# A change to a kernel

A Trainium2 kernel in Tile for eight cores. Each change is traced through the code before it is run; then its result is given, and at the end why.

## The kernel

This version passes the check below.

~~~python
import concourse.bass as bass
from concourse import mybir
F32 = mybir.dt.float32
BF = mybir.dt.bfloat16
FH = mybir.dt.float16
U32 = mybir.dt.uint32
I32 = mybir.dt.int32
ALU = mybir.AluOpType
AF = mybir.ActivationFunctionType
AX = mybir.AxisListType
C8 = ("core_a", "core_b", "hbm")
GROUPS = [list(range(8))]
BIG = 1.0e16
CAP = 384
NCH = CAP // 128
WIN = 208
LOS = (0, 48)
FORCE_DENSE = False
ORDER = ()
def input_shard_spec():
    return {"x": (C8, None), "adj": (C8, None)}
class K:
    pass
def kernel(tc, ins, outs):
    nc = tc.nc
    with (
        tc.sbuf_pool(name="cst", bufs=1) as cst,
        tc.sbuf_pool(name="wk", bufs=2) as wk,
        tc.sbuf_pool(name="wk4", bufs=4) as wk4,
        tc.tile_pool(name="ps", bufs=8, space=bass.MemoryType.PSUM) as psp,
        tc.tile_pool(name="dr", bufs=1, space=bass.MemoryType.DRAM) as dr,
    ):
        body(tc, nc, ins, outs[0], cst, wk, wk4, psp, dr)
def body(tc, nc, ins, out, cst, wk, wk4, psp, dr):
    v, s, t, g, sp = nc.vector, nc.scalar, nc.tensor, nc.gpsimd, nc.sync
    def psf():
        return psp.tile([128, 512], F32, name="psf", tag="ps")
    def psb():
        return psp.tile([128, 1024], BF, name="psb", tag="ps")
    def mm(o, l, r, first, last):
        t.matmul(o, l, r, start=first, stop=last)
    def T(name, shape, dt=BF, tag=None):
        return cst.tile(shape, dt, name=name, tag=tag or name)
    def cp(eng, o, i):
        if eng is s:
            s.copy(o, i)
        else:
            eng.tensor_copy(o, i)
    ET_ = mybir.EngineType
    plan = []
    st = {}
    def at(when, fn):
        plan.append((when, len(plan), fn))
    def run_plan():
        todo = [plan[i] for i in ORDER] if ORDER else sorted(plan, key=lambda e: (e[0], e[1]))
        plan.clear()
        with tc.manual_schedule(engines={ET_.PE, ET_.Activation, ET_.DVE}):
            for _, _, fn in todo:
                fn()
    s.preload_act_table_set("natural_log_exp_and_others")
    x0 = T("x0", [128, 2, 256])
    sp.dma_start(out=x0[:], in_=ins["x"][:, :].rearrange("(a p) c -> p a c", p=128))
    adj = T("adj", [128, 2, 2048])
    for a in range(2):
        for hf in range(2):
            sp.dma_start(
                out=adj[:, a, hf * 1024 : hf * 1024 + 1024],
                in_=ins["adj"][a * 128 : a * 128 + 128, hf * 1024 : hf * 1024 + 1024],
            )
    def load(name, shape, src, dt=BF, eng=sp):
        w = T(name, shape, dt)
        eng.dma_start(out=w[:], in_=src)
        return w
    nw = load("nw", [128, 2], ins["L0_gnn_node_w"][:, :].rearrange("(c p) o -> p (c o)", p=128))
    E = load("E", [128, 2, 256], ins["L0_gnn_edge_w"][:, :].rearrange("(c p) e -> p c e", p=128))
    fc1 = T("fc1", [128, 4, 2, 256])
    for e in range(0, 4, 2):
        sp.dma_start(out=fc1[:, e : e + 2, :, :], in_=ins["L0_ffn_fc1_w"][e : e + 2, :, :].rearrange("e (c p) i -> p e c i", p=128))
    g0b = load("g0b", [1, 256], ins["L0_gnn_bias"][:].unsqueeze(0))
    gt5 = T("gt5", [5, 256])
    sp.dma_start(out=gt5[0:4, :], in_=ins["L0_ffn_gate_w"][:, :])
    sp.dma_start(out=gt5[4:5, :], in_=ins["L0_ffn_thr_w"][:, :])
    W0 = load("W0", [128, 2, 256], ins["L0_gnn_weight"][:, :].rearrange("(c p) e -> p c e", p=128))
    fc2 = T("fc2", [128, 4, 2, 256])
    for e in range(0, 4, 2):
        sp.dma_start(out=fc2[:, e : e + 2, :, :], in_=ins["L0_ffn_fc2_w"][e : e + 2, :, :].rearrange("e (c p) o -> p e c o", p=128))
    lA = T("lA", [128, 2, 4, 32])
    lB = T("lB", [128, 256])
    v.memset(lA[:], 0.0)
    v.memset(lB[:], 0.0)
    for c in range(2):
        sp.dma_start(
            out=lA[:, c, :, 0:16],
            in_=ins["L0_ffn_lora_A"][:, c * 128 : c * 128 + 128, :].rearrange("e p r -> p e r"),
        )
    for e in range(4):
        sp.dma_start(out=lB[e * 32 : e * 32 + 16, :], in_=ins["L0_ffn_lora_B"][e, :, :])
    mx8 = load("mx8", [8, 256], ins["L1_ffn_mixer_w"][:, :])
    mxb = load("mxb", [1, 8], ins["L1_ffn_mixer_b"][:].unsqueeze(0))
    eb = load("eb", [8, 256], ins["L1_ffn_expert_biases"][:, :])
    Wk = T("Wk", [128, 2, 8, 64])
    Wv = T("Wv", [128, 2, 8, 64])
    Wq = T("Wq", [128, 2, 8, 64])
    Wo = T("Wo", [128, 4, 256])
    ew = T("ew", [128, 8, 2, 256])
    def l1_loads():
        def gated(o, i):
            first = o[0:1, 0:1, 0:1, 0:1] if len(o.shape) == 4 else o[0:1, 0:1, 0:1]
            v.memset(first, 0.0)
            sp.dma_start(out=o, in_=i)
        for w_, nm in ((Wk, "L1_gnn_Wks"), (Wv, "L1_gnn_Wvs")):
            for c in range(2):
                gated(w_[:, c, :, :], ins[nm][:, c * 128 : c * 128 + 128, :].rearrange("h p k -> p h k"))
        gated(Wo[:], ins["L1_gnn_Wo"][:, :, :].rearrange("(u w) k o -> (w k) u o", w=2))
        for c in range(2):
            gated(Wq[:, c, :, :], ins["L1_gnn_Wqs"][:, c * 128 : c * 128 + 128, :].rearrange("h p k -> p h k"))
        for k in range(0, 8, 2):
            gated(ew[:, k : k + 2, :, :], ins["L1_ffn_expert_weights"][k : k + 2, :, :].rearrange("e (c p) i -> p e c i", p=128))
    at(29.3, l1_loads)
    onesf = T("onesf", [128, 128], F32)
    onesb = T("onesb", [1, 128])
    epsc = T("epsc", [128, 1], F32)
    code = T("code", [128, 2048], FH)
    v.memset(onesf[:], 1.0)
    v.memset(epsc[:], 1e-5)
    v.memset(onesb[:], 1.0)
    identf = T("identf", [128, 128], F32)
    ident = T("ident", [128, 128])
    for q in range(4):
        g.iota(code[:, q * 512 : q * 512 + 512], pattern=[[1, 512]], base=1 + q * 512, channel_multiplier=0, allow_small_or_imprecise_dtypes=True)
        if q == 0:
            g.affine_select(identf[:], onesf[:], pattern=[[1, 128]], compare_op=ALU.is_equal, fill=0.0, base=0, channel_multiplier=-1)
    tri = T("tri", [128, 128], FH)
    nones = T("nones", [128, 32], F32)
    gc = T("gc", [128, 4], F32)
    halfm = T("halfm", [128, 2], FH)
    skc = T("skc", [128, NCH, 16], F32)
    ob64 = T("ob64", [128, 128], FH)
    dup = T("dup", [128, 4, 4, 32], FH)
    Pz = [[T(f"Pz{w}{i}", [128, 256]) for i in range(3)] for w in range(2)]
    v.memset(tri[:], 0.0)
    v.memset(nones[:], -1.0)
    v.memset(halfm[:], 0.0)
    v.memset(halfm[0:64, 0:1], 1.0)
    v.memset(halfm[64:128, 1:2], 1.0)
    for j in range(4):
        b = slice(j * 32, j * 32 + 32)
        for i, val in enumerate(((0.0, 0.0, WIN + 0.5, -1.0e6), (384.0, 128.0, 1.0e6, LOS[1] - 0.5))[j % 2]):
            v.memset(gc[b, i : i + 1], val)
    v.memset(ob64[:], 0.0)
    for j in range(2):
        v.memset(ob64[j * 64 : j * 64 + 64, j * 64 : j * 64 + 64], 1.0)
    for w in range(2):
        for i in range(3):
            if w == 0:
                v.memset(Pz[w][i][:, WIN:256], 0.0)
            else:
                v.memset(Pz[w][i][:, 0 : LOS[1]], 0.0)
    def consts1():
        for j in range(4):
            b = slice(j * 32, j * 32 + 32)
            g.affine_select(
                tri[b, b], (nones if j % 2 else onesf)[b, 0:32], pattern=[[1, 32]],
                compare_op=ALU.is_ge if j % 2 else ALU.is_gt, fill=0.0, base=0, channel_multiplier=-1,
            )
        g.iota(skc[:], pattern=[[-128, NCH], [1, 16]], base=0, channel_multiplier=-1, allow_small_or_imprecise_dtypes=True)
    ln = {}
    def ln_stats(key, xt, aa):
        for a in aa:
            st = T(f"st{key}{a}", [128, 6], F32)
            v.bn_stats(out=st[:], in_=xt[:, a, :])
            ln[key, a] = st
    def ln_stats2(key, aa):
        for a in aa:
            mv = T(f"mv{key}{a}", [128, 2], F32)
            v.bn_aggr(out=mv[:], in_=ln[key, a][:])
            rs = T(f"rs{key}{a}", [128, 1], F32)
            s.activation(rs[:], mv[:, 1:2], AF.Ln, bias=epsc[:])
            s.activation(rs[:], rs[:], AF.Exp, scale=-0.5)
            ln[key, a] = (mv, rs)
    def ln_apply(key, xt, xn, aa):
        for a in aa:
            mv, rs = ln[key, a]
            v.tensor_scalar(
                out=xn[:, a, :], in0=xt[:, a, :], scalar1=mv[:, 0:1], scalar2=rs[:],
                op0=ALU.subtract, op1=ALU.mult,
            )
    def rowsT(xn, xT, aa, eng):
        p = psb()
        n = len(aa) * 128
        for c in range(2):
            for i, a in enumerate(aa):
                o = c * n + i * 128
                t.transpose(p[:, o : o + 128], xn[:, a, c * 128 : c * 128 + 128], ident[:])
        cp(eng, xT[:, :, aa[0] * 128 : aa[0] * 128 + n], p[:, 0 : 2 * n].rearrange("p (c r) -> p c r", c=2))
    def wpiece(w_flat, srcs, b, eng, scale=None):
        p = psb()
        for i, sr in enumerate(srcs):
            t.transpose(p[:, i * 128 : i * 128 + 128], sr, ident[:])
        o = w_flat[:, b * 128 : (b + len(srcs)) * 128]
        if scale is not None and eng is s:
            s.mul(o, p[:, 0 : len(srcs) * 128], scale)
        elif scale is not None:
            v.tensor_scalar(out=o, in0=p[:, 0 : len(srcs) * 128], scalar1=scale, scalar2=None, op0=ALU.mult)
        else:
            cp(eng, o, p[:, 0 : len(srcs) * 128])
    def wt_at(when, step, name, srcs, outshape, engs=(s,), scale=None):
        w = T(name, outshape)
        axes = " ".join(f"x{i}" for i in range(len(outshape) - 1))
        flat = w[:].rearrange(f"p {axes} -> p ({axes})")
        for n, b in enumerate(range(0, len(srcs), 4)):
            at(when + n * step, lambda b=b, n=n: wpiece(flat, srcs[b : b + 4], b, engs[n % len(engs)], scale))
        return w
    xn0 = T("xn0", [128, 2, 256])
    xnT0 = T("xnT0", [128, 2, 256])
    lg = T("lg", [128, 2], F32)
    def ident_():
        v.tensor_copy(ident[:], identf[:])
    at(9.5, ident_)
    at(11.0, lambda: ln_stats(0, x0, (0, 1)))
    at(11.5, lambda: ln_stats2(0, (0, 1)))
    at(12.7, lambda: ln_apply(0, x0, xn0, (0, 1)))
    at(14.2, lambda: rowsT(xn0, xnT0, (0, 1), s))
    def logits():
        plg = psf()
        for a in range(2):
            for c in range(2):
                mm(plg[:, a : a + 1], xnT0[:, c, a * 128 : a * 128 + 128], nw[:, c : c + 1], c == 0, c == 1)
        s.copy(lg[:], plg[:, 0:2])
    at(15.0, logits)
    ag0 = dr.tile([2048, 256], BF, name="ag0")
    lgall = T("lgall", [128, 8, 2], F32)
    cand = T("cand", [128, 2, 32], FH)
    cand2 = T("cand2", [128, 2, 32], FH)
    J = T("J", [128, 2, 17], FH)
    rowsum = T("rowsum", [128, 2], F32)
    junk = T("junk", [128, 2048])
    deg = T("deg", [128, 2], F32)
    degh = T("degh", [128, 2], FH)
    off = T("off", [128, 2], F32)
    off1 = T("off1", [128, 2], F32)
    end = T("end", [128, 2], F32)
    vals = T("vals", [128, 2, 4, 512], FH, tag="UT1")
    R = T("R", [128, 2, CAP], FH)
    slot1 = code[:, 0:CAP]
    idx = [T(f"idx{a}", [128, NCH, 2], U32) for a in range(2)]
    def seg_mul(a, q, eng):
        sl = slice(q * 512, q * 512 + 512)
        eng.tensor_tensor(out=vals[:, a, q, :], in0=adj[:, a, sl], in1=code[:, sl], op=ALU.mult)
    def seg_max(a, q):
        v.max(out=cand[:, a, q * 8 : q * 8 + 8], in_=vals[:, a, q, :])
    def top16(a):
        v.max(out=J[:, a, 0:8], in_=cand[:, a, :])
    def top16b(a):
        v.match_replace(out=cand2[:, a, :], in_to_replace=J[:, a, 0:8], in_values=cand[:, a, :], imm_value=0.0)
    def top16c(a):
        v.max(out=J[:, a, 8:16], in_=cand2[:, a, :])
    def degree(a):
        has = wk.tile([128, 16], F32, name="has")
        v.tensor_scalar(out=has[:], in0=J[:, a, 0:16], scalar1=0.5, scalar2=0.0, op0=ALU.is_gt, op1=ALU.add, accum_out=deg[:, a : a + 1])
        v.tensor_copy(degh[:, a : a + 1], deg[:, a : a + 1])
    Jp = [T(f"Jp{a}", [128, 2, 17], FH) for a in range(2)]
    def slots(a):
        poff = psf()
        mm(poff[:, 0:1], tri[:], degh[:, a : a + 1], True, True)
        v.tensor_scalar(out=off[:, a : a + 1], in0=poff[:, 0:1], scalar1=gc[:, 0:1], scalar2=None, op0=ALU.add)
        v.tensor_scalar(out=off1[:, a : a + 1], in0=off[:, a : a + 1], scalar1=1.0, scalar2=None, op0=ALU.add)
        v.tensor_add(end[:, a : a + 1], off[:, a : a + 1], deg[:, a : a + 1])
        v.tensor_copy(J[:, a, 16:17], off[:, a : a + 1])
    def slots2(a):
        cl = wk.tile([128, CAP], FH, name="cl")
        v.tensor_scalar(out=cl[:], in0=slot1, scalar1=off1[:, a : a + 1], scalar2=end[:, a : a + 1], op0=ALU.max, op1=ALU.min)
        st["cl", a] = cl
        v.tensor_tensor(
            out=Jp[a][:], in0=J[:, a, :].unsqueeze(1).to_broadcast([128, 2, 17]),
            in1=halfm[:].unsqueeze(2).to_broadcast([128, 2, 17]), op=ALU.mult,
        )
    def slots3(a):
        v.tensor_tensor(out=R[:, a, :], in0=st.pop(("cl", a))[:], in1=slot1, op=ALU.is_equal)
    psl = {}
    def select(a):
        psel = psf()
        psl[a] = psel
        for c in range(NCH):
            mm(psel[:, c * 34 : c * 34 + 34], R[:, a, c * 128 : c * 128 + 128], Jp[a][:].rearrange("p h k -> p (h k)"), True, True)
    def indices(a):
        pv = psl[a][:, 0 : NCH * 34].rearrange("p (c h k) -> p c h k", c=NCH, h=2)
        oh = wk.tile([128, NCH, 2, 16], F32, name="oh")
        v.tensor_tensor(
            out=oh[:], in0=skc[:].unsqueeze(2).to_broadcast([128, NCH, 2, 16]),
            in1=pv[:, :, :, 16:17].to_broadcast([128, NCH, 2, 16]), op=ALU.add,
        )
        st["oh", a] = oh
    def indices2(a):
        pv = psl[a][:, 0 : NCH * 34].rearrange("p (c h k) -> p c h k", c=NCH, h=2)
        oh = st.pop(("oh", a))
        v.scalar_tensor_tensor(out=oh[:], in0=oh[:], scalar=0.0, in1=pv[:, :, :, 0:16], op0=ALU.is_equal, op1=ALU.mult)
        st["oh", a] = oh
    def indices3(a):
        oh = st.pop(("oh", a))
        codes = wk.tile([128, NCH, 2], F32, name="codes")
        v.tensor_reduce(out=codes[:], in_=oh[:], axis=AX.X, op=ALU.add)
        v.tensor_scalar(out=codes[:], in0=codes[:], scalar1=-1.0, scalar2=0.0, op0=ALU.add, op1=ALU.max)
        v.tensor_scalar(out=idx[a][:], in0=codes[:], scalar1=2047.0, scalar2=None, op0=ALU.min)
    for q in range(4):
        at(12.0 + q, lambda q=q: seg_mul(0, q, g if q == 3 else v))
        at(12.1 + q, lambda q=q: seg_max(0, q))
    at(15.05, lambda: seg_mul(1, 0, g))
    at(15.06, consts1)
    for q in range(1, 4):
        at(15.07 + q * 0.01, lambda q=q: seg_mul(1, q, g))
    at(16.0, lambda: top16(0))
    at(16.01, lambda: top16b(0))
    at(16.02, lambda: top16c(0))
    at(16.03, lambda: degree(0))
    at(16.8, lambda: seg_max(1, 0))
    at(17.0, lambda: slots(0))
    at(17.01, lambda: slots2(0))
    at(17.02, lambda: slots3(0))
    at(18.5, lambda: select(0))
    at(18.6, lambda: seg_max(1, 1))
    at(18.7, lambda: indices(0))
    at(18.71, lambda: indices2(0))
    at(18.72, lambda: indices3(0))
    at(20.5, lambda: seg_max(1, 2))
    at(20.6, lambda: seg_max(1, 3))
    at(20.7, lambda: top16(1))
    at(20.71, lambda: top16b(1))
    at(20.72, lambda: top16c(1))
    at(20.73, lambda: degree(1))
    at(22.0, lambda: slots(1))
    at(22.01, lambda: slots2(1))
    at(22.02, lambda: slots3(1))
    at(23.0, lambda: select(1))
    at(23.4, lambda: indices(1))
    at(23.41, lambda: indices2(1))
    at(23.42, lambda: indices3(1))
    for a in range(2):
        at(12.75 + 2.1 * a, lambda a=a: s.activation(junk[:], adj[:, a, :], AF.Copy, accum_out=rowsum[:, a : a + 1]))
    M0 = T("M0", [128, 2, 256])
    qt0 = T("qt0", [128, 2, 256])
    x0b = T("x0b", [128, 2, 256], F32)
    ET = wt_at(16.0, 1, "ET", [E[:, dc, c * 128 : c * 128 + 128] for c in range(2) for dc in range(2)], [128, 2, 256])
    def m0_():
        pm = psf()
        for dc in range(2):
            for c in range(2):
                mm(pm[:, dc * 256 : dc * 256 + 256], ET[:, c, dc * 128 : dc * 128 + 128], ET[:, c, :], c == 0, c == 1)
        s.mul(M0[:].rearrange("p c e -> p (c e)"), pm[:], -1.0)
    def qt0_():
        pq = psf()
        for ec in range(2):
            for dc in range(2):
                mm(pq[:, ec * 256 : ec * 256 + 256], M0[:, dc, ec * 128 : ec * 128 + 128], xnT0[:, dc, :], dc == 0, dc == 1)
        s.copy(qt0[:].rearrange("p c r -> p (c r)"), pq[:])
    def x0b_(a):
        if a == 0:
            st["pb"] = psf()
            mm(st["pb"][:, 0:256], onesb[:], g0b[:], True, True)
        v.tensor_tensor(out=x0b[:, a, :], in0=x0[:, a, :], in1=st["pb"][:, 0:256], op=ALU.add)
    at(17.5, m0_)
    at(18.0, qt0_)
    at(29.1, lambda: x0b_(0))
    at(29.11, lambda: x0b_(1))
    nd = {}
    na = T("na", [128, 2], F32)
    def node1():
        m1 = wk.tile([128, 1], F32, name="m1")
        v.reduce_max(out=m1[:], in_=lgall[:].rearrange("p r a -> p (r a)"), axis=AX.X)
        pt = psf()
        t.transpose(pt[0:1, 0:128], m1[:], identf[:])
        nd["pt"] = pt
    def node2():
        m2 = wk.tile([1, 1], F32, name="m2")
        v.tensor_reduce(out=m2[:], in_=nd["pt"][0:1, 0:128], axis=AX.X, op=ALU.max, negate=True)
        pt2 = psf()
        mm(pt2[:, 0:1], onesf[0:1, :], m2[:], True, True)
        nd["pt2"] = pt2
    def node3():
        nmax = wk.tile([128, 1], F32, name="nmax")
        v.tensor_copy(nmax[:], nd["pt2"][:, 0:1])
        ex = wk.tile([128, 16], F32, name="ex")
        es = wk.tile([128, 1], F32, name="es")
        s.activation(ex[:], lgall[:].rearrange("p r a -> p (r a)"), AF.Exp, bias=nmax[:], accum_out=es[:])
        s.activation(na[:], lg[:], AF.Exp, bias=nmax[:])
        pt3 = psf()
        mm(pt3[:, 0:1], onesf[:], es[:], True, True)
        nd["pt3"] = pt3
    def node4():
        rt = wk.tile([128, 1], F32, name="rt")
        v.reciprocal(rt[:], nd["pt3"][:, 0:1])
        v.tensor_scalar(out=na[:], in0=na[:], scalar1=rt[:], scalar2=None, op0=ALU.mult)
    at(27.35, node1)
    at(27.55, node2)
    at(27.9, node3)
    at(28.6, node4)
    selfc = T("selfc", [128, 2], F32)
    selfn = T("selfn", [128, 2], F32)
    spos = T("spos", [128, 2], F32)
    flag = T("flag", [128, 1], I32)
    nf = T("nf", [128, 1], F32)
    offw = T("offw", [128, 2, 3], F32)
    offwh = T("offwh", [128, 2, 3], FH)
    ck = {}
    def selfcode():
        pv = nc.vector.partition_id()
        for a in range(2):
            sj = wk.tile([128, 128], F32, name="sj")
            v.tensor_tensor_reduce(
                out=sj[:], in0=identf[:], in1=code[:, bass.ds(pv * 256 + a * 128, 128)], scale=1.0, scalar=0.0,
                op0=ALU.mult, op1=ALU.add, accum_out=selfc[:, a : a + 1],
            )
    def windows():
        v.tensor_scalar(out=offw[:, :, 0], in0=off[:], scalar1=gc[:, 1:2], scalar2=1.0, op0=ALU.subtract, op1=ALU.add)
        v.tensor_scalar(out=offw[:, :, 1], in0=end[:], scalar1=gc[:, 1:2], scalar2=None, op0=ALU.subtract)
    def selfinfo(a):
        if True:
            has = wk.tile([128, 16], F32, name="has2")
            v.tensor_scalar(out=has[:], in0=J[:, a, 0:16], scalar1=selfc[:, a : a + 1], scalar2=0.0, op0=ALU.is_equal, op1=ALU.add, accum_out=selfn[:, a : a + 1])
            has = wk.tile([128, 16], F32, name="has3")
            v.tensor_scalar(out=has[:], in0=J[:, a, 0:16], scalar1=selfc[:, a : a + 1], scalar2=0.0, op0=ALU.is_gt, op1=ALU.add, accum_out=spos[:, a : a + 1])
    def rowinfo():
        v.tensor_add(offw[:, :, 2], offw[:, :, 0], spos[:])
        v.tensor_copy(offwh[:], offw[:])
        ptot = psf()
        mm(ptot[:, 0:2], ob64[:], degh[:], True, True)
        pd = psf()
        for j in range(4):
            mm(pd[:, j * 6 : j * 6 + 6], dup[:, j, :, :].rearrange("p w m -> p (w m)"), offwh[:].rearrange("p a k -> p (a k)"), True, True)
        ck["tot"], ck["pd"] = ptot, pd
    def complete():
        bad = wk.tile([128, 10], F32, name="bad")
        v.tensor_tensor(out=bad[:, 0:2], in0=rowsum[:], in1=deg[:], op=ALU.not_equal)
        v.tensor_scalar(out=bad[:, 2:4], in0=selfn[:], scalar1=1.0, scalar2=None, op0=ALU.not_equal)
        v.tensor_scalar(out=bad[:, 4:6], in0=offw[:, :, 1], scalar1=gc[:, 2:3], scalar2=None, op0=ALU.is_gt)
        v.tensor_scalar(out=bad[:, 6:8], in0=offw[:, :, 0], scalar1=1.0, scalar2=gc[:, 3:4], op0=ALU.subtract, op1=ALU.is_lt)
        ck["badv"] = bad
    def complete2():
        bad = ck["badv"]
        v.tensor_scalar(out=bad[:, 8:10], in0=ck["tot"][:, 0:2], scalar1=CAP + 0.5, scalar2=None, op0=ALU.is_gt)
        nbad = wk.tile([128, 1], F32, name="nbad")
        v.tensor_reduce(out=nbad[:], in_=bad[:], axis=AX.X, op=ALU.add)
        pbad = psf()
        mm(pbad[:, 0:1], onesf[:], nbad[:], True, True)
        ck["bad"] = pbad
    def flags():
        v.tensor_scalar(out=flag[:], in0=ck["bad"][:, 0:1], scalar1=0.0, scalar2=None, op0=ALU.is_gt)
        if FORCE_DENSE:
            v.memset(flag[:], 1)
        v.tensor_scalar(out=nf[:], in0=flag[:], scalar1=-1.0, scalar2=1.0, op0=ALU.mult, op1=ALU.add)
    maskA = T("maskA", [128, 2, 256])
    maskD = [[T(f"maskD{ti}{w}", [128, WIN]) for w in range(2)] for ti in range(4)]
    dsc = T("dsc", [128, 4, 2, 3], F32)
    def mask0(a):
        cl = wk.tile([128, 256], FH, name="cl0")
        v.tensor_scalar(out=cl[:], in0=code[:, 0:256], scalar1=offw[:, a, 0:1], scalar2=offw[:, a, 1:2], op0=ALU.max, op1=ALU.min)
        st["cl0", a] = cl
    def mask0b(a):
        cl = st.pop(("cl0", a))
        ne = wk.tile([128, 256], FH, name="ne0")
        v.tensor_tensor(out=ne[:], in0=cl[:], in1=code[:, 0:256], op=ALU.not_equal)
        v.tensor_scalar(out=maskA[:, a, :], in0=ne[:], scalar1=BIG, scalar2=None, op0=ALU.mult)
    def mask1v(ti, w):
        a, j = ti // 2, (ti % 2) * 2 + w
        sl = code[:, LOS[w] : LOS[w] + WIN]
        cl = wk.tile([128, WIN], FH, name="cl1v")
        v.tensor_scalar(out=cl[:], in0=sl, scalar1=dsc[:, j, a, 0:1], scalar2=dsc[:, j, a, 1:2], op0=ALU.max, op1=ALU.min)
        sb = wk.tile([128, WIN], BF, name="sb1v")
        v.tensor_scalar(out=sb[:], in0=sl, scalar1=dsc[:, j, a, 2:3], scalar2=-0.01, op0=ALU.is_equal, op1=ALU.mult)
        st["m1", ti, w] = (cl, sb)
    def mask1w(ti, w):
        sl = code[:, LOS[w] : LOS[w] + WIN]
        cl, sb = st.pop(("m1", ti, w))
        ne = wk.tile([128, WIN], BF, name="ne1v")
        v.tensor_tensor(out=ne[:], in0=cl[:], in1=sl, op=ALU.not_equal)
        v.scalar_tensor_tensor(out=maskD[ti][w][:], in0=ne[:], scalar=BIG, in1=sb[:], op0=ALU.mult, op1=ALU.add)
    def mask1(ti, w):
        a, j = ti // 2, (ti % 2) * 2 + w
        sl = code[:, LOS[w] : LOS[w] + WIN]
        md = maskD[ti][w]
        cl = wk.tile([128, WIN], FH, name="cl1")
        g.tensor_scalar(out=cl[:], in0=sl, scalar1=dsc[:, j, a, 0:1], scalar2=dsc[:, j, a, 1:2], op0=ALU.max, op1=ALU.min)
        dd = wk.tile([128, WIN], FH, name="dd1")
        g.tensor_tensor(out=dd[:], in0=cl[:], in1=sl, op=ALU.subtract)
        g.tensor_tensor(out=dd[:], in0=dd[:], in1=dd[:], op=ALU.mult)
        eq = wk.tile([128, WIN], BF, name="eq1")
        g.tensor_scalar(out=eq[:], in0=dd[:], scalar1=0.5, scalar2=BIG, op0=ALU.is_gt, op1=ALU.mult)
        sb = wk.tile([128, WIN], BF, name="sb1")
        g.tensor_scalar(out=sb[:], in0=sl, scalar1=dsc[:, j, a, 2:3], scalar2=-0.01, op0=ALU.is_equal, op1=ALU.mult)
        g.tensor_tensor(out=md[:], in0=eq[:], in1=sb[:], op=ALU.add)
    at(22.9, selfcode)
    at(27.4, windows)
    at(27.6, lambda: mask0(0))
    at(27.61, lambda: mask0b(0))
    at(28.0, lambda: selfinfo(0))
    at(28.01, lambda: selfinfo(1))
    at(28.02, rowinfo)
    at(28.4, complete)
    at(28.41, complete2)
    at(28.9, flags)
    at(29.2, lambda: v.tensor_copy(dsc[:].rearrange("p j a k -> p (j a k)"), ck["pd"][:, 0:24]))
    at(30.4, lambda: mask0(1))
    at(30.41, lambda: mask0b(1))
    at(21.9, lambda: v.tensor_copy(dup[:], identf[:].rearrange("p (j m) -> p j m", j=4).unsqueeze(2).to_broadcast([128, 4, 4, 32])))
    gwT = T("gwT", [128, 2, 8])
    mwT = T("mwT", [128, 2, 8])
    BFm = T("BFm", [128, 256])
    def gates():
        p = psb()
        for c in range(2):
            t.transpose(p[:, c * 8 : c * 8 + 5], gt5[:, c * 128 : c * 128 + 128], ident[0:5, 0:5])
        s.copy(gwT[:, :, 0:5], p[:, 0:16].rearrange("p (c k) -> p c k", c=2)[:, :, 0:5])
    def mixers():
        p = psb()
        for c in range(2):
            t.transpose(p[:, c * 8 : c * 8 + 8], mx8[:, c * 128 : c * 128 + 128], ident[0:8, 0:8])
        s.copy(mwT[:].rearrange("p c k -> p (c k)"), p[:, 0:16])
    def bfm():
        pbf = psf()
        for e in range(4):
            for oc in range(2):
                mm(pbf[e * 32 : e * 32 + 32, 0:256], BT[:, oc, e * 32 : e * 32 + 32], fc2T[:, oc, e, :], oc == 0, oc == 1)
        s.copy(BFm[:], pbf[:, 0:256])
    at(19.9, gates)
    at(49.2, mixers)
    fc1T = wt_at(18.7, 0.75, "fc1T", [fc1[:, e, hc, ic * 128 : ic * 128 + 128] for e in range(4) for ic in range(2) for hc in range(2)], [128, 4, 2, 256])
    fc2T = wt_at(23.5, 0.8, "fc2T", [fc2[:, e, dc, oc * 128 : oc * 128 + 128] for oc in range(2) for e in range(4) for dc in range(2)], [128, 2, 4, 256])
    BT = wt_at(27.45, 1, "BT", [lB[:, oc * 128 : oc * 128 + 128] for oc in range(2)], [128, 2, 128])
    at(37.5, bfm)
    WkT = wt_at(37.2, 0.5, "WkT", [Wk[:, dc, 2 * u : 2 * u + 2, :].rearrange("p h k -> p (h k)") for u in range(4) for dc in range(2)], [128, 4, 256], scale=-0.125)
    WvT = wt_at(44.3, 2.2, "WvT", [Wv[:, dc, 2 * u : 2 * u + 2, :].rearrange("p h k -> p (h k)") for u in range(4) for dc in range(2)], [128, 4, 256])
    Wvo = T("Wvo", [128, 2, 8, 256])
    def wvo(h, eng):
        u, rows = h // 2, slice((h % 2) * 64, (h % 2) * 64 + 64)
        p = psf()
        for dc in range(2):
            mm(p[:, dc * 256 : dc * 256 + 256], WvT[rows, u, dc * 128 : dc * 128 + 128], Wo[rows, u, :], True, True)
        cp(eng, Wvo[:, :, h, :], p[:].rearrange("p (c o) -> p c o", c=2))
    def exchange0():
        with tc.collective(replica_groups=GROUPS, shared_outs=[ag0[:], lgall[:]], sems=2) as cc:
            r0, r1 = cc.sems
            i0 = cc.remote_dma_broadcast_einops(
                ag0[:].rearrange("(r a p) c -> r a p c", r=8, p=128), xn0[:], remote_sem=r0, repeat="R p a c -> S R a p c"
            )
            i1 = cc.remote_dma_broadcast_einops(lgall[:], lg[:], remote_sem=r1, repeat="R p a -> S p R a")
            cc.wait_inc(r0, i0, acquire=[ag0[:]])
            cc.wait_inc(r1, i1, acquire=[lgall[:]])
    def gather(name, src, a, hf, gs):
        gt = T(f"{name}{a}{hf}", [128, NCH, 256], tag=f"gat{a * 2 + hf}")
        for c in range(NCH):
            g.indirect_dma_start(
                out=gt[:, c, :], out_offset=None, in_=src,
                in_offset=bass.IndirectOffsetOnAxis(ap=idx[a][:, c, hf : hf + 1], axis=0),
            )
        gs[a * 2 + hf] = gt
    g0 = {}
    at(15.2, exchange0)
    at(20.4, lambda: [gather("ga", ag0[:], 0, hf, g0) for hf in range(2)])
    at(24.8, lambda: [gather("ga", ag0[:], 1, hf, g0) for hf in range(2)])
    def dense(lvl, src, qt):
        nh = 1 if lvl == 0 else 8
        with tc.sbuf_pool(name=f"dn{lvl}", bufs=1) as dn:
            xr = dn.tile([128, 16, 256], BF, name="xr")
            sp.dma_start(out=xr[:], in_=src[:].rearrange("(j p) c -> p j c", p=128))
            xT = dn.tile([128, 2, 2048], BF, name="xT")
            for j in range(0, 16, 4):
                p = psb()
                for c in range(2):
                    for jj in range(4):
                        o = c * 512 + jj * 128
                        t.transpose(p[:, o : o + 128], xr[:, j + jj, c * 128 : c * 128 + 128], ident[:])
                for c in range(2):
                    v.tensor_copy(xT[:, c, j * 128 : j * 128 + 512], p[:, c * 512 : c * 512 + 512])
            mk = dn.tile([128, 2048], BF, name="mk")
            sm = dn.tile([128, 2048], F32, name="dsm")
            P = dn.tile([128, 2048], BF, name="dP")
            mn4 = dn.tile([128, 4], F32, name="mn4")
            mn = dn.tile([128, 1], F32, name="dmn")
            rsum = dn.tile([128, 1], F32, name="drs")
            for a in range(2):
                if lvl == 0:
                    v.tensor_scalar(out=mk[:], in0=adj[:, a, :], scalar1=0.0, scalar2=BIG, op0=ALU.is_le, op1=ALU.mult)
                else:
                    ey = dn.tile([128, 2048], BF, name="ey", tag="ep")
                    v.tensor_scalar(out=ey[:], in0=code[:], scalar1=selfc[:, a : a + 1], scalar2=None, op0=ALU.is_equal)
                    v.tensor_tensor(out=mk[:], in0=adj[:, a, :], in1=ey[:], op=ALU.max)
                    v.tensor_scalar(out=mk[:], in0=mk[:], scalar1=-BIG, scalar2=BIG, op0=ALU.mult, op1=ALU.add)
                    v.tensor_scalar(out=ey[:], in0=ey[:], scalar1=-0.01, scalar2=None, op0=ALU.mult)
                    v.tensor_tensor(out=mk[:], in0=mk[:], in1=ey[:], op=ALU.add)
                UTd = dn.tile([128, nh, 2, 128], BF, name="UTd")
                for h in range(nh):
                    lq = dn.tile([128, 2, 128], BF, name="lq")
                    for ec in range(2):
                        i = qt(a, h, ec)
                        o = lq[:, ec, :]
                        if lvl:
                            o = o.rearrange("p (w r) -> p w r", w=4)
                        v.tensor_copy(o, i)
                    for b in range(4):
                        ps = psf()
                        for ec in range(2):
                            mm(ps[:], lq[:, ec, :], xT[:, ec, b * 512 : b * 512 + 512], ec == 0, ec == 1)
                        v.tensor_tensor_reduce(
                            out=sm[:, b * 512 : b * 512 + 512], in0=ps[:], in1=mk[:, b * 512 : b * 512 + 512], scale=1.0, scalar=3.0e38,
                            op0=ALU.add, op1=ALU.min, accum_out=mn4[:, b : b + 1],
                        )
                    v.tensor_reduce(out=mn[:], in_=mn4[:], axis=AX.X, op=ALU.min)
                    s.activation(P[:], sm[:], AF.Exp, bias=mn[:], scale=-1.0, accum_out=rsum[:])
                    v.reciprocal(rsum[:], rsum[:])
                    v.tensor_scalar(out=P[:], in0=P[:], scalar1=rsum[:], scalar2=None, op0=ALU.mult)
                    if lvl == 0:
                        v.tensor_tensor(out=P[:], in0=P[:], in1=adj[:, a, :], op=ALU.mult)
                    PT = dn.tile([128, 16, 128], BF, name="dPT", tag="ep")
                    for j in range(0, 16, 8):
                        p = psb()
                        for jj in range(8):
                            t.transpose(p[:, jj * 128 : jj * 128 + 128], P[:, (j + jj) * 128 : (j + jj) * 128 + 128], ident[:])
                        s.copy(PT[:, j : j + 8, :].rearrange("p j r -> p (j r)"), p[:])
                    pu = psf()
                    for dc in range(2):
                        for j in range(16):
                            mm(pu[:, dc * 128 : dc * 128 + 128], xr[:, j, dc * 128 : dc * 128 + 128], PT[:, j, :], j == 0, j == 15)
                    v.tensor_copy(UTd[:, h, :, :], pu[:, 0:256].rearrange("p (c r) -> p c r", c=2))
                po = psf()
                for h in range(nh):
                    for dc in range(2):
                        mm(po[:, 0:256], UTd[:, h, dc, :], W0[:, dc, :] if lvl == 0 else Wvo[:, dc, h, :], h == 0 and dc == 0, h == nh - 1 and dc == 1)
                if lvl == 0:
                    v.scalar_tensor_tensor(out=x0b[:, a, :], in0=po[:, 0:256], scalar=na[:, a : a + 1], in1=x0b[:, a, :], op0=ALU.mult, op1=ALU.add)
                else:
                    v.tensor_tensor(out=x2[:, a, :], in0=x2[:, a, :], in1=po[:, 0:256], op=ALU.add)
    regs = {}
    def fallback0():
        regs["rv"] = nc.values_load(flag[0:1, 0:1], min_val=0, max_val=1)
        with tc.If(regs["rv"] > 0):
            dense(0, ag0, lambda a, h, ec: qt0[:, ec, a * 128 : a * 128 + 128])
    def fallback1():
        with tc.If(regs["rv"] > 0):
            dense(1, ag1, lambda a, h, ec: qt1[:, ec, 4 * a : 4 * a + 4, h, :])
    at(32.4, fallback0)
    at(61.0, fallback1)
    x1 = T("x1", [128, 2, 256], F32)
    x2 = T("x2", [128, 2, 256], F32)
    xts = {}
    def make_xt(key, gs, ti, eng):
        p = psb()
        for c in range(NCH):
            for ec in range(2):
                o = ec * CAP + c * 128
                t.transpose(p[:, o : o + 128], gs[ti][:, c, ec * 128 : ec * 128 + 128], ident[:])
        xt = wk4.tile([128, 2, CAP], BF, name="xt")
        cp(eng, xt[:].rearrange("p c r -> p (c r)"), p[:, 0 : 2 * CAP])
        xts[key, ti] = xt
    def soft_min(key, ps, mask, n):
        sm = wk4.tile([128, 256], F32, name="sm")
        mn = wk4.tile([128, 1], F32, name="mn")
        v.tensor_tensor_reduce(out=sm[:, 0:n], in0=ps, in1=mask, scale=1.0, scalar=3.0e38, op0=ALU.add, op1=ALU.min, accum_out=mn[:])
        pe = wk4.tile([128, 256], BF, name="pe")
        rsum = wk4.tile([128, 1], F32, name="rsum")
        s.activation(pe[:, 0:n], sm[:, 0:n], AF.Exp, bias=mn[:], scale=-1.0, accum_out=rsum[:])
        st[key] = (pe, rsum)
    def soft_inv(key):
        ri = wk4.tile([128, 1], F32, name="ri")
        v.reciprocal(ri[:], st[key][1][:])
        st["ri", key] = ri
    def soft_norm(key, out, n):
        if ("ri", key) not in st:
            soft_inv(key)
        pe, rsum = st.pop(key)
        ri = st.pop(("ri", key))
        v.tensor_scalar(out=out, in0=pe[:, 0:n], scalar1=ri[:], scalar2=None, op0=ALU.mult)
    def a0_scores(a):
        ps = psf()
        for j in range(4):
            for ec in range(2):
                r = a * 128 + j * 32
                w = j % 2
                mm(ps[j * 32 : j * 32 + 32, 0:256], qt0[:, ec, r : r + 32], xts[0, a * 2 + j // 2][:, ec, w * 128 : w * 128 + 256], ec == 0, ec == 1)
        soft_min((0, a), ps[:, 0:256], maskA[:, a, :], 256)
    def a0_norm(a):
        P = wk.tile([128, 256], BF, name="P0")
        soft_norm((0, a), P[:], 256)
        st["P0", a] = P
    def a0_T(a):
        P = st.pop(("P0", a))
        p = psb()
        for c in range(2):
            t.transpose(p[:, c * 128 : c * 128 + 128], P[:, c * 128 : c * 128 + 128], ident[:])
        PT = wk.tile([128, 2, 128], BF, name="PT0")
        v.tensor_copy(PT[:].rearrange("p c r -> p (c r)"), p[:, 0:256])
        st["PT0", a] = PT
    def a0_U(a):
        PT = st.pop(("PT0", a))
        pu = psf()
        for j in range(4):
            w = j % 2
            for dc in range(2):
                o = dc * 128 + j * 32
                for c in range(2):
                    mm(pu[:, o : o + 32], g0[a * 2 + j // 2][:, w + c, dc * 128 : dc * 128 + 128], PT[:, c, j * 32 : j * 32 + 32], c == 0, c == 1)
        UT = wk.tile([128, 2, 128], BF, name="UT0")
        s.activation(UT[:].rearrange("p c r -> p (c r)"), pu[:, 0:256], AF.Copy, scale=nf[:])
        st["UT0", a] = UT
    def a0_out(a):
        UT = st.pop(("UT0", a))
        po = psf()
        for dc in range(2):
            mm(po[:, 0:256], UT[:, dc, :], W0[:, dc, :], dc == 0, dc == 1)
        v.scalar_tensor_tensor(out=x1[:, a, :], in0=po[:, 0:256], scalar=na[:, a : a + 1], in1=x0b[:, a, :], op0=ALU.mult, op1=ALU.add)
    xn1 = T("xn1", [128, 2, 256])
    xnT1 = T("xnT1", [128, 2, 256])
    hT = T("hT", [128, 4, 2, 256], tag="fc2")
    wg = T("wg", [128, 2, 4], F32)
    def gating1(a):
        pg = psf()
        st["pg", a] = pg
        for c in range(2):
            mm(pg[:, 0:5], xnT1[:, c, a * 128 : a * 128 + 128], gwT[:, c, 0:5], c == 0, c == 1)
    def gating2(a):
        pg = st.pop(("pg", a))
        gm = wk.tile([128, 1], F32, name="gm")
        v.tensor_reduce(out=gm[:], in_=pg[:, 0:4], axis=AX.X, op=ALU.max)
        t5 = wk.tile([128, 5], F32, name="t5")
        v.tensor_scalar(out=t5[:, 4:5], in0=pg[:, 4:5], scalar1=-1.0, scalar2=None, op0=ALU.mult)
        v.tensor_scalar(out=t5[:, 0:4], in0=pg[:, 0:4], scalar1=gm[:], scalar2=None, op0=ALU.subtract)
        s.activation(t5[:], t5[:], AF.Exp)
        st["t5", a] = t5
    def gating3(a):
        t5 = st.pop(("t5", a))
        den = wk.tile([128, 2], F32, name="den")
        v.tensor_reduce(out=den[:, 0:1], in_=t5[:, 0:4], axis=AX.X, op=ALU.add)
        v.tensor_scalar(out=den[:, 1:2], in0=t5[:, 4:5], scalar1=4.0, scalar2=4.0, op0=ALU.mult, op1=ALU.add)
        v.reciprocal(den[:], den[:])
        st["t5d", a] = (t5, den)
    def gating4(a):
        t5, den = st.pop(("t5d", a))
        wgt = wk.tile([128, 4], F32, name="wgt")
        v.tensor_scalar(out=wgt[:], in0=t5[:, 0:4], scalar1=den[:, 0:1], scalar2=den[:, 1:2], op0=ALU.mult, op1=ALU.subtract)
        ws = wk.tile([128, 1], F32, name="ws")
        v.tensor_scalar(out=wgt[:], in0=wgt[:], scalar1=0.0, scalar2=0.0, op0=ALU.max, op1=ALU.add, accum_out=ws[:])
        st["wgt", a] = (wgt, ws)
    def gating5(a):
        wgt, ws = st.pop(("wgt", a))
        v.scalar_tensor_tensor(out=ws[:], in0=ws[:], scalar=0.0, in1=ws[:], op0=ALU.is_equal, op1=ALU.add)
        v.reciprocal(ws[:], ws[:])
        v.tensor_scalar(out=wg[:, a, :], in0=wgt[:], scalar1=ws[:], scalar2=None, op0=ALU.mult)
    def hidden(a, e2):
        ph = psf()
        for e in range(2):
            for hc in range(2):
                o = (e * 2 + hc) * 128
                for ic in range(2):
                    mm(ph[:, o : o + 128], fc1T[:, e2 * 2 + e, ic, hc * 128 : hc * 128 + 128], xnT1[:, ic, a * 128 : a * 128 + 128], ic == 0, ic == 1)
        o = hT[:, e2 * 2 : e2 * 2 + 2, :, a * 128 : a * 128 + 128].rearrange("p e c r -> p (e c) r")
        i = ph[:].rearrange("p (u r) -> p u r", u=4)
        s.activation(o, i, AF.Relu)
    def lora(a):
        plo = psf()
        for e in range(4):
            for hc in range(2):
                mm(plo[:, e * 32 : e * 32 + 32], hT[:, e, hc, a * 128 : a * 128 + 128], lA[:, hc, e, :], hc == 0, hc == 1)
        low = wk.tile([128, 4, 32], BF, name="low")
        v.tensor_tensor(
            out=low[:], in0=plo[:, 0:128].rearrange("p (e r) -> p e r", r=32),
            in1=wg[:, a, :].unsqueeze(2).to_broadcast([128, 4, 32]), op=ALU.mult,
        )
        st["low", a] = low
    def lora2(a):
        low = st.pop(("low", a))
        p = psb()
        t.transpose(p[:, 0:128], low[:].rearrange("p e r -> p (e r)"), ident[:])
        loT = wk.tile([128, 128], BF, name="loT")
        s.copy(loT[:], p[:, 0:128])
        st["loT", a] = loT
    def lora3(a):
        loT = st.pop(("loT", a))
        pf = psf()
        mm(pf[:, 0:256], loT[:], BFm[:], True, True)
        v.tensor_tensor(out=x2[:, a, :], in0=x1[:, a, :], in1=pf[:, 0:256], op=ALU.add)
    xn2 = T("xn2", [128, 2, 256])
    xnT2 = T("xnT2", [128, 2, 256])
    S0 = 30.9
    for a in range(2):
        b = S0 + 5.8 * a
        at(b - 3.9, lambda a=a: make_xt(0, g0, a * 2, s))
        at(b - 1.0, lambda a=a: make_xt(0, g0, a * 2 + 1, s))
        at(b, lambda a=a: a0_scores(a))
        at(b + 2.2, lambda a=a: a0_norm(a))
        at(b + 2.6, lambda a=a: a0_T(a))
        at(b + 3.4, lambda a=a: a0_U(a))
        at(b + 4.2, lambda a=a: a0_out(a))
        at(b + 5.5, lambda a=a: ln_stats(1, x1, (a,)))
        at(b + 5.8, lambda a=a: ln_stats2(1, (a,)))
        at(b + 6.9, lambda a=a: ln_apply(1, x1, xn1, (a,)))
        at(b + 7.3, lambda a=a: rowsT(xn1, xnT1, (a,), s))
        at(b + 8.3, lambda a=a: gating1(a))
        at(b + 8.4, lambda a=a: hidden(a, 0))
        at(b + 9.0, lambda a=a: gating2(a))
        at(b + 9.3, lambda a=a: hidden(a, 1))
        at(b + 9.7, lambda a=a: gating3(a))
        at(b + 9.9, lambda a=a: gating4(a))
        at(b + 10.2, lambda a=a: gating5(a))
        at(b + 10.9, lambda a=a: lora(a))
        at(b + 12.2, lambda a=a: lora2(a))
        at(b + 12.8, lambda a=a: lora3(a))
        at(b + 13.7, lambda a=a: ln_stats(2, x2, (a,)))
        at(b + 13.9, lambda a=a: ln_stats2(2, (a,)))
        at(b + 15.0, lambda a=a: ln_apply(2, x2, xn2, (a,)))
        at(b + 15.4, lambda a=a: rowsT(xn2, xnT2, (a,), s))
    for h in range(8):
        at(53.2 + 0.8 * h, lambda h=h: wvo(h, s if h % 2 else v))
    for i in range(8):
        ti, w = i // 2, i % 2
        if i < 5:
            at(S0 + (3.9, 7.35, 17.0, 21.2, 22.4)[i], lambda ti=ti, w=w: mask1v(ti, w))
            at(S0 + (3.9, 7.35, 17.0, 21.2, 22.4)[i] + 0.01, lambda ti=ti, w=w: mask1w(ti, w))
        else:
            at(S0, lambda ti=ti, w=w: mask1(ti, w))
    ag1 = dr.tile([2048, 256], BF, name="ag1")
    def exchange1():
        with tc.collective(replica_groups=GROUPS, shared_outs=[ag1[:]], sems=2) as cc:
            agv = ag1[:].rearrange("(r a p) c -> r a p c", r=8, p=128)
            incs = []
            for a in range(2):
                incs.append(cc.remote_dma_broadcast_einops(agv[:, a, :, :], xn2[:, a, :], remote_sem=cc.sems[a], repeat="R p c -> S R p c"))
            for a in range(2):
                cc.wait_inc(cc.sems[a], incs[a], acquire=[ag1[:]])
    qT = T("qT", [128, 4, 256])
    qt1 = T("qt1", [128, 2, 8, 8, 32])
    g1 = {}
    def q_(a, u2):
        p = psf()
        for u in range(2):
            for dc in range(2):
                mm(p[:, u * 128 : u * 128 + 128], Wq[:, dc, 4 * u2 + 2 * u : 4 * u2 + 2 * u + 2, :].rearrange("p h k -> p (h k)"), xnT2[:, dc, a * 128 : a * 128 + 128], dc == 0, dc == 1)
        cp(s if u2 else v, qT[:, 2 * u2 : 2 * u2 + 2, a * 128 : a * 128 + 128], p[:, 0:256].rearrange("p (u r) -> p u r", u=2))
    def qt_(a, h):
        u, rows = h // 2, slice((h % 2) * 64, (h % 2) * 64 + 64)
        p = psf()
        for ec in range(2):
            mm(p[:, ec * 128 : ec * 128 + 128], WkT[rows, u, ec * 128 : ec * 128 + 128], qT[rows, u, a * 128 : a * 128 + 128], True, True)
        cp(s if h % 2 else v, qt1[:, :, a * 4 : a * 4 + 4, h, :], p[:, 0:256].rearrange("p (e j r) -> p e j r", e=2, j=4))
    at(52.3, exchange1)
    for a in range(2):
        b = (48.4, 53.0)[a]
        for u2 in range(2):
            at(b, lambda a=a, u2=u2: q_(a, u2))
        for h in range(8):
            at(b + 0.8 + 0.35 * h, lambda a=a, h=h: qt_(a, h))
    ewT = wt_at(55.9, 0.5, "ewT", [ew[:, k, oc, ic * 128 : ic * 128 + 128] for ic in range(2) for k in range(8) for oc in range(2)], [128, 2, 8, 256], engs=(s, v))
    at(53.0, lambda: [gather("gb", ag1[:], ti // 2, ti % 2, g1) for ti in range(4)])
    UT1 = T("UT1", [128, 2, 8, 256])
    x3 = T("x3", [128, 2, 256], F32)
    def b_scores(n):
        ti, w, gg = n // 4, (n // 2) % 2, n % 2
        lo = w * 128 + LOS[w]
        ps = psf()
        for ec in range(2):
            mm(ps[:, 0:WIN], qt1[:, ec, ti * 2 + w, gg * 4 : gg * 4 + 4, :].rearrange("p h r -> p (h r)"), xts[1, ti][:, ec, lo : lo + WIN], ec == 0, ec == 1)
        st["ps", n] = ps
    def b_min(n):
        ti, w = n // 4, (n // 2) % 2
        soft_min((1, n), st.pop(("ps", n))[:, 0:WIN], maskD[ti][w][:], WIN)
    def b_norm(n):
        w = (n // 2) % 2
        P = Pz[w][((n // 4) * 2 + n % 2) % 3]
        soft_norm((1, n), P[:, LOS[w] : LOS[w] + WIN], WIN)
        st["P1", n] = P
    def b_T(n):
        if n % 2 == 0:
            st["pT"] = psb()
        p = st["pT"]
        P = st.pop(("P1", n))
        for c in range(2):
            o = c * 256 + (n % 2) * 128
            t.transpose(p[:, o : o + 128], P[:, c * 128 : c * 128 + 128], ident[:])
    def b_PT(n, eng):
        PT = wk4.tile([128, 2, 256], BF, name="PT1")
        cp(eng, PT[:].rearrange("p c r -> p (c r)"), st["pT"][:, 0:512])
        st["PT1", n // 2] = PT
    def b_U(ti, dc):
        if True:
            pu = psf()
            for w in range(2):
                for c in range(2):
                    mm(pu[:, w * 256 : w * 256 + 256], g1[ti][:, w + c, dc * 128 : dc * 128 + 128], st["PT1", ti * 2 + w][:, c, :], c == 0, c == 1)
            s.activation(
                UT1[:, dc, :, ti * 64 : ti * 64 + 64].rearrange("p h (w r) -> p w h r", w=2),
                pu[:].rearrange("p (w h r) -> p w h r", w=2, h=8), AF.Copy, scale=nf[:],
            )
    def b_out(a, h2):
        if h2 == 0:
            st["po", a] = psf()
        po = st["po", a]
        for h in range(2 * h2, 2 * h2 + 2):
            for dc in range(2):
                mm(po[:, 0:256], UT1[:, dc, h, a * 128 : a * 128 + 128], Wvo[:, dc, h, :], h == 0 and dc == 0, h == 7 and dc == 1)
        if h2 == 3:
            v.tensor_tensor(out=x3[:, a, :], in0=x2[:, a, :], in1=po[:, 0:256], op=ALU.add)
    xn3 = T("xn3", [128, 2, 256])
    xnT3 = T("xnT3", [128, 2, 256])
    ce = T("ce", [128, 2, 8], F32)
    cT = T("cT", [8, 256])
    fin = T("fin", [128, 2, 256])
    def mix1(a):
        pg = psf()
        for c in range(2):
            mm(pg[:, 0:8], xnT3[:, c, a * 128 : a * 128 + 128], mwT[:, c, :], c == 0, False)
        mm(pg[:, 0:8], onesb[:], mxb[:], False, True)
        st["pm", a] = pg
    def mix2(a):
        pg = st.pop(("pm", a))
        gm = wk.tile([128, 1], F32, name="gm2")
        v.tensor_reduce(out=gm[:], in_=pg[:, 0:8], axis=AX.X, op=ALU.max, negate=True)
        ws = wk.tile([128, 1], F32, name="ws2")
        s.activation(ce[:, a, :], pg[:, 0:8], AF.Exp, bias=gm[:], accum_out=ws[:])
        st["ws", a] = ws
    def mix3(a):
        ws = st.pop(("ws", a))
        v.reciprocal(ws[:], ws[:])
        v.tensor_scalar(out=ce[:, a, :], in0=ce[:, a, :], scalar1=ws[:], scalar2=None, op0=ALU.mult)
    def mix3b(a):
        cb = wk.tile([128, 8], BF, name="cb")
        v.tensor_copy(cb[:], ce[:, a, :])
        p = psb()
        t.transpose(p[0:8, 0:128], cb[:], ident[:])
        s.copy(cT[:, a * 128 : a * 128 + 128], p[0:8, 0:128])
    def mix4(a):
        pb = psf()
        mm(pb[:, 0:256], cT[:, a * 128 : a * 128 + 128], eb[:], True, True)
        v.tensor_tensor(out=x3[:, a, :], in0=x3[:, a, :], in1=pb[:, 0:256], op=ALU.add)
    def zmm(a, kp):
        pz = psf()
        for dc in range(2):
            mm(pz[:], xnT3[:, dc, a * 128 : a * 128 + 128], ewT[:, dc, kp * 2 : kp * 2 + 2, :].rearrange("p k o -> p (k o)"), dc == 0, dc == 1)
        st["z", a, kp] = pz
    def zacc(a, kp, k):
        pz = st["z", a, kp]
        if True:
            last = kp == 3 and k == 1
            v.scalar_tensor_tensor(
                out=(fin if last else x3)[:, a, :], in0=pz[:, k * 256 : k * 256 + 256], scalar=ce[:, a, kp * 2 + k : kp * 2 + k + 1],
                in1=x3[:, a, :], op0=ALU.mult, op1=ALU.add,
            )
    A0, U = 63.0, 0.8
    for ti in range(4):
        at(A0 + (4 * ti - 4.2) * U, lambda ti=ti: make_xt(1, g1, ti, s))
        for dc in range(2):
            at(A0 + (4 * ti + 5.6) * U + 0.01 * dc, lambda ti=ti, dc=dc: b_U(ti, dc))
    for n in range(16):
        at(A0 + (n - 2.5) * U, lambda n=n: b_scores(n))
        at(A0 + (n - 1.5) * U, lambda n=n: b_min(n))
        at(A0 + (n + 0.4) * U, lambda n=n: soft_inv((1, n)))
        at(A0 + (n + 0.6) * U, lambda n=n: b_norm(n))
        at(A0 + (n + 0.8) * U, lambda n=n: b_T(n))
        if n % 2:
            at(A0 + (n + 0.9) * U, lambda n=n: b_PT(n, v))
    for a in range(2):
        b = A0 + (8 * a + 10.5) * U
        for h2 in range(4):
            at(b + 0.5 * h2, lambda a=a, h2=h2: b_out(a, h2))
        b += 2.0
        at(b + 0.0, lambda a=a: ln_stats(3, x3, (a,)))
        at(b + 0.4, lambda a=a: ln_stats2(3, (a,)))
        at(b + 1.1, lambda a=a: ln_apply(3, x3, xn3, (a,)))
        at(b + 1.5, lambda a=a: rowsT(xn3, xnT3, (a,), s))
        at(b + 2.1, lambda a=a: mix1(a))
        at(b + 2.2, lambda a=a: mix2(a))
        for kp in range(4):
            at(b + 2.3 + kp * 0.8, lambda a=a, kp=kp: zmm(a, kp))
            for k in range(2):
                at(b + 3.2 + kp * 0.8 + k * 0.4, lambda a=a, kp=kp, k=k: zacc(a, kp, k))
        at(b + 2.9, lambda a=a: mix3(a))
        at(b + 2.95, lambda a=a: mix3b(a))
        at(b + 4.0, lambda a=a: mix4(a))
    every = T("every", [128, 2, 8, 256], tag="qt1")
    def exchange2():
        with tc.collective(replica_groups=GROUPS, shared_outs=[every[:]], sems=2) as cc:
            incs = []
            for a in range(2):
                incs.append(cc.remote_dma_broadcast_einops(every[:, a, :, :], fin[:, a, :], remote_sem=cc.sems[a], repeat="R p c -> S p R c"))
            for a in range(2):
                cc.wait_inc(cc.sems[a], incs[a], acquire=[every[:, a, :, :]])
    at(1000, exchange2)
    run_plan()
    ov = out[:, :].rearrange("(r a p) c -> p r a c", r=8, p=128)
    for a in range(2):
        sp.dma_start(out=ov[:, :, a, :], in_=every[:, a, :, :])
~~~

## The check

Each version is built for the chip and then run in the instruction-level simulator with its race detector on. The run must end, and the outputs must be finite and agree with the reference within bounds. A version can fail by a data race, a semaphore race, a deadlock, NaN or inf, wrong values, a read of memory that it has not written, or a refusal by the build. The simulator fills memory that was never written with NaN and refuses most reads of bytes that still belong to an earlier tile. Tile gives a tile its slot at its first write; tiles of one tag take their slots in the order in which the code first writes them, while other ready work may be reordered; a deadlock over slots is found when the kernel is built. The race detector takes semaphore waits and drains, with what follows from them, as order. Queue order serves between TensorE's matmuls and transposes, except in the row-tile case below; on another engine it does not order a compute instruction's write after an earlier compute instruction's read, whatever the distance. It also counts as data races, when nothing orders them, two engines on one PSUM bank and 32-partition quadrant, reads included; two matmuls from different row tiles of one tiling mode into one bank and quadrant; and two Pool instructions in which different Q7 cores both read or both write the same 16 partitions, the cores being counted from each operand's start partition. A wait on an engine's compute instruction covers its earlier compute instructions. Most reads of SBUF or PSUM bytes last written under another tensor's name are refused, padding included.

## Change 1, to the kernel above

~~~diff
--- before.py
+++ after.py
@@ -559,12 +559,14 @@
     at(24.8, lambda: [gather("ga", ag0[:], 1, hf, g0) for hf in range(2)])
     def dense(lvl, src, qt):
         nh = 1 if lvl == 0 else 8
+        banks = [psf(), psf()]
+        pbt = psb()
         with tc.sbuf_pool(name=f"dn{lvl}", bufs=1) as dn:
             xr = dn.tile([128, 16, 256], BF, name="xr")
             sp.dma_start(out=xr[:], in_=src[:].rearrange("(j p) c -> p j c", p=128))
             xT = dn.tile([128, 2, 2048], BF, name="xT")
             for j in range(0, 16, 4):
-                p = psb()
+                p = pbt
                 for c in range(2):
                     for jj in range(4):
                         o = c * 512 + jj * 128
@@ -597,7 +599,7 @@
                             o = o.rearrange("p (w r) -> p w r", w=4)
                         v.tensor_copy(o, i)
                     for b in range(4):
-                        ps = psf()
+                        ps = banks[b % 2]
                         for ec in range(2):
                             mm(ps[:], lq[:, ec, :], xT[:, ec, b * 512 : b * 512 + 512], ec == 0, ec == 1)
                         v.tensor_tensor_reduce(
@@ -612,16 +614,16 @@
                         v.tensor_tensor(out=P[:], in0=P[:], in1=adj[:, a, :], op=ALU.mult)
                     PT = dn.tile([128, 16, 128], BF, name="dPT", tag="ep")
                     for j in range(0, 16, 8):
-                        p = psb()
+                        p = pbt
                         for jj in range(8):
                             t.transpose(p[:, jj * 128 : jj * 128 + 128], P[:, (j + jj) * 128 : (j + jj) * 128 + 128], ident[:])
                         s.copy(PT[:, j : j + 8, :].rearrange("p j r -> p (j r)"), p[:])
-                    pu = psf()
+                    pu = banks[0]
                     for dc in range(2):
                         for j in range(16):
                             mm(pu[:, dc * 128 : dc * 128 + 128], xr[:, j, dc * 128 : dc * 128 + 128], PT[:, j, :], j == 0, j == 15)
                     v.tensor_copy(UTd[:, h, :, :], pu[:, 0:256].rearrange("p (c r) -> p c r", c=2))
-                po = psf()
+                po = banks[1]
                 for h in range(nh):
                     for dc in range(2):
                         mm(po[:, 0:256], UTd[:, h, dc, :], W0[:, dc, :] if lvl == 0 else Wvo[:, dc, h, :], h == 0 and dc == 0, h == nh - 1 and dc == 1)
~~~

### Trace

1. The hunks, in order.
   - Hunk 1, head of `dense`: adds `banks = [psf(), psf()]` and `pbt = psb()`, three tiles of pool `ps` (tag `ps`, 8 slots of one 2 KiB bank). The xT loop takes `p = pbt`.
   - Hunk 2, score loop: `ps = banks[b % 2]`, [128,512] F32.
   - Hunk 3, P transposes: `p = pbt`. The U product: `pu = banks[0]`, columns 0:256. The output product: `po = banks[1]`, columns 0:256.
   - No semaphore, SBUF tag, shape or index expression changes.

2. Sizes and names. `psf()` is 512 × 4 = 2048 bytes; `psb()` is 1024 × 2 = 2048 bytes. Both fill one bank. The xT loop writes `c * 512 + jj * 128` up to 512+384+128 = 1024 elements. The P loop writes `jj * 128` up to 1024. `pbt` remains BF and `banks` remain F32, so each transpose still has its input dtype and no tile is used under two dtypes.

3. Where are the tiles made? `dense` is called under `with tc.If(regs["rv"] > 0)`, so the calls and all accesses sit inside the If. First writes come in the order `pbt` (j=0 transpose), `banks[0]` (b=0), `banks[1]` (b=1). The call order differs, but a slot is given at first write, so that does not matter.

4. Can three held slots starve? At 32.4 the earlier PSUM tiles have had their readers: `ck["pd"]` is read at 29.2, `ck["bad"]` at 28.9, `st["pb"]` at 29.11, and `a0_scores(0)` at 30.9 reads `ps` in its own `soft_min`. At 61.0, `fallback1` was appended before the `b_scores(0)` entry of the same time, (0-2.5)*0.8+63 = 61.0, so it precedes it. `make_xt(1, g1, 0, s)` at 59.64 copies its bank out; the `wvo` calls end at 58.8 and the `ewT` pieces at 59.4. Nothing is held across either If. Three of eight slots are needed, and no other `ps` tile is asked for within `dense`. No cycle over slots appears.

5. xT loop with one bank. j=0: eight transposes, then two `v.tensor_copy` reads. j=4: transposes overwrite bytes that VectorE read. Is that write after read ordered? These are accesses of one Tile tile, so the PE write gets a wait on the VectorE copies; the order does not rest on a queue. j=12 repeats it. The last copies are also waited for by the first P transpose.

6. P transposes: j=0 writes `pbt`, `s.copy` reads all of it; j=8 transposes wait for that copy. The next h waits for the ScalarE copy of j=8. At a=1 the same holds. Only overlap is lost.

7. Score loop. b=0 writes banks[0], VectorE reduces it into `sm[:, 0:512]`; b=1 uses banks[1]; b=2 overwrites banks[0] after the b=0 reduction; b=3 overwrites banks[1] after b=1. Each score is consumed into `sm` and `mn4` before its bank is rewritten, so nothing later needs a replaced score.

8. Does `pu` collide with scores? banks[0] was last read at b=2. `pu` follows through `PT`, which depends on P, on `sm` and on all four reductions, and Tile adds the bank's own dependency. Next h, b=0 waits for the copy into `UTd`.

9. Accumulation bits. The Trainium skill's PSUM page says a `first_mm` matmul clears bits over the whole bank in the quadrants written, not data. Every b starts with `ec == 0`. In `pu`, dc=1's start at j=0 clears bits of the dc=0 columns, but that group ended at j=15 and its data stays. `po` starts once, at h=0 and dc=0, and its group of 2·nh matmuls is not interrupted. No open group shares its bank with another.

10. `po` on banks[1]: last earlier reader is b=3 of the last h; at a=1, b=1 rewrites it only after the `x0b` or `x2` update reads `po`. The columns read, 0:256, are exactly those written, so stale score columns 256:512 never reach a result. Cross-engine use of a bank is serialised too: PSUM safety by bank is part of Tile's dependency tracking.

11. Manual order: PE, ScalarE and VectorE run as written. Every producer is written before its consumer and every overwrite after its reader, so the added waits point backward and cannot form a cycle. If the flag is 0, none of this executes, and the main path is untouched.

12. Weighing: the riskiest new access is the b=2 matmul into banks[0] while the b=0 reduction may still be reading; it is closed by both being accesses to one tile, `ps = banks[b % 2]`, for which Tile emits the wait. Nothing found leads to a failure; the forecast is a pass, with less overlap in the dense branch.

Verdict before the run: it passes the check (chance of passing: 91 in 100).

### Result

The version passed the check.

## Why change 1 passed

A near version deadlocked:

~~~text
concourse.bass_interp.DeadlockException: Deadlock detected!
Tile every_282 (needed by I-3283, InstRemoteDMABroadcastHostgenTriggerAnt from kernel.py::978) is waiting for a slot of tag 'qt1' of pool 'cst' (bufs=1); all of that tag's slots are held by qt1_273.
Tile psb_1489 (needed by I-1482, BassTileConditionalBlock from kernel.py::638) is waiting for a slot of tag 'ps' of pool 'ps' (bufs=8); only 1 of that tag's slots is held (by psf_1458), but this control-flow block can't start until as many are free as its body uses.
If the tiles on a line above must be live at the same time, raise bufs= for their tag or give some of them another tag.
[cut]
~~~

From that version to this one:

~~~diff
--- before.py
+++ after.py
@@ -17,5 +17,5 @@
 LOS = (0, 48)
 FORCE_DENSE = False
-ORDER = (0, 1, 2, 9, 13, 7, 15, 10, 17, 3, 19, 8, 4, 46, 11, 24, 18, 5, 12, 57, 14, 20, 21, 22, 23, 47, 6, 16, 29, 77, 78, 87, 33, 73, 25, 79, 48, 34, 26, 27, 28, 35, 36, 75, 30, 71, 53, 37, 31, 38, 39, 72, 32, 83, 58, 70, 88, 61, 49, 59, 54, 40, 74, 41, 50, 62, 42, 63, 43, 92, 68, 64, 84, 55, 67, 80, 93, 44, 45, 152, 65, 60, 69, 81, 150, 85, 56, 66, 51, 52, 153, 76, 94, 82, 90, 95, 96, 89, 97, 151, 142, 117, 118, 98, 99, 100, 119, 101, 102, 120, 103, 105, 121, 107, 104, 108, 109, 122, 106, 123, 124, 110, 125, 154, 126, 111, 112, 127, 113, 114, 128, 130, 115, 132, 133, 134, 129, 131, 116, 135, 143, 164, 136, 166, 137, 165, 160, 167, 138, 139, 168, 169, 140, 189, 141, 170, 171, 144, 174, 172, 86, 173, 155, 184, 176, 158, 175, 177, 178, 179, 145, 180, 186, 163, 146, 181, 159, 182, 185, 192, 147, 156, 183, 161, 193, 187, 148, 149, 205, 206, 191, 216, 210, 221, 217, 196, 211, 91, 227, 207, 222, 157, 243, 238, 208, 228, 212, 218, 219, 190, 239, 213, 223, 199, 162, 188, 244, 224, 209, 229, 240, 220, 232, 225, 214, 265, 215, 230, 233, 241, 260, 261, 242, 245, 266, 246, 202, 254, 247, 234, 226, 249, 194, 235, 248, 231, 250, 236, 276, 255, 237, 251, 267, 262, 195, 252, 197, 287, 198, 256, 257, 268, 263, 253, 282, 277, 288, 264, 258, 269, 270, 271, 293, 272, 259, 294, 295, 283, 289, 273, 296, 278, 200, 297, 298, 279, 284, 285, 299, 274, 300, 275, 280, 290, 286, 301, 281, 291, 303, 302, 201, 292, 315, 203, 306, 316, 204, 304, 305, 307, 317, 312, 308, 309, 318, 310, 319, 311, 320, 313, 321, 322, 323, 324, 325, 326, 327, 314, 340, 328, 331, 329, 341, 334, 330, 332, 342, 333, 337, 335, 336, 338, 339, 343)
+ORDER = ()
 def input_shard_spec():
     return {"x": (C8, None), "adj": (C8, None)}
@@ -560,4 +560,6 @@
     def dense(lvl, src, qt):
         nh = 1 if lvl == 0 else 8
+        banks = [psf(), psf()]
+        pbt = psb()
         with tc.sbuf_pool(name=f"dn{lvl}", bufs=1) as dn:
             xr = dn.tile([128, 16, 256], BF, name="xr")
@@ -565,5 +567,5 @@
             xT = dn.tile([128, 2, 2048], BF, name="xT")
             for j in range(0, 16, 4):
-                p = psb()
+                p = pbt
                 for c in range(2):
                     for jj in range(4):
@@ -598,5 +600,5 @@
                         v.tensor_copy(o, i)
                     for b in range(4):
-                        ps = psf()
+                        ps = banks[b % 2]
                         for ec in range(2):
                             mm(ps[:], lq[:, ec, :], xT[:, ec, b * 512 : b * 512 + 512], ec == 0, ec == 1)
@@ -613,14 +615,14 @@
                     PT = dn.tile([128, 16, 128], BF, name="dPT", tag="ep")
                     for j in range(0, 16, 8):
-                        p = psb()
+                        p = pbt
                         for jj in range(8):
                             t.transpose(p[:, jj * 128 : jj * 128 + 128], P[:, (j + jj) * 128 : (j + jj) * 128 + 128], ident[:])
                         s.copy(PT[:, j : j + 8, :].rearrange("p j r -> p (j r)"), p[:])
-                    pu = psf()
+                    pu = banks[0]
                     for dc in range(2):
                         for j in range(16):
                             mm(pu[:, dc * 128 : dc * 128 + 128], xr[:, j, dc * 128 : dc * 128 + 128], PT[:, j, :], j == 0, j == 15)
                     v.tensor_copy(UTd[:, h, :, :], pu[:, 0:256].rearrange("p (c r) -> p c r", c=2))
-                po = psf()
+                po = banks[1]
                 for h in range(nh):
                     for dc in range(2):
~~~

The easiest place to break was `tc.If(regs["rv"] > 0)` around `dense`. The near version's message states the rule: a control-flow block "can't start until as many are free as its body uses". Its one held slot, `psf_1458`, was enough to block it with `bufs=8`, so its body was charged all 8 slots (inferred).

By plan index, that `ORDER` runs 221, `b_scores(3)`, before 91, `fallback1`, and 222, `b_min(3)`, after it. The bank written at 221 therefore waits for a read that stands behind the If, and the If waits for that bank. `psf_1458` is likely that tile. The `every_282` line likely follows from this, since the blocked `dense(1, ...)` still has to read `qt1`.

Here two things differ. `ORDER = ()` sorts the plan: `fallback1` and `b_scores(0)` both fall at 61.0, and index 91 precedes 205, so no score bank is open at the If. That order also protects the passing kernel, whose `dense` still calls `psf()` and `psb()` per use. Second, `banks = [psf(), psf()]` and `pbt = psb()` cut the body to 3 slots, so even one held bank would leave room; the old `ORDER` with this body is not run.

Reuse of the three tiles is ordered because Tile tracks accesses to each tile.

On a chip. No chip run of this version is shown, and a pass in the simulator leaves that open.

The trace in hindsight. Step 4 decided it: it found no PSUM tile held across either If, placed `fallback1` ahead of `b_scores(0)` at the tie of 61.0, and counted three of eight slots. The recounts agree: `wvo` ends at 58.8, `ewT` at 59.4, `make_xt(1, g1, 0, s)` is at 59.64.

Step 4 did not state that the block must find all its slots free before it starts; the near version's message supplies that. The result settles the slot doubt of step 4 and, for the simulator, the tile-reuse questions of steps 5 to 10 so far as the run entered `dense`, which no output shows.

To carry over. Under a manual order, when an If body's PSUM tiles or the schedule around it change, count the slots the body uses and list every other tile of that tag, not used in the body, written before the If and read after it; the two together must fit `bufs`.
